# A change to a kernel

A Trainium2 kernel in Tile for eight cores. Each change is traced through the code before it is run; then its result is given, and at the end why.

## The inputs

From the reference program:

~~~python
kernel_name = 'mk_flamingo_gated_d2_seqx_r8_11a623'
~~~

The reference program's inputs, by name, type and shape, before any split over the cores:

~~~text
x: bfloat16 [16, 128, 128]
ctx_1024: bfloat16 [16, 128, 128]
g_xattn: bfloat16 [2]
g_ffn: bfloat16 [2]
L0_xattn_Wq: bfloat16 [128, 128]
L0_xattn_bq: bfloat16 [128]
L0_xattn_Wk: bfloat16 [128, 128]
L0_xattn_bk: bfloat16 [128]
L0_xattn_Wv: bfloat16 [128, 128]
L0_xattn_bv: bfloat16 [128]
L0_xattn_Wo: bfloat16 [128, 128]
L0_xattn_bo: bfloat16 [128]
L0_ffn_router_w: bfloat16 [128, 8]
L0_ffn_router_b: bfloat16 [8]
L0_ffn_w1: bfloat16 [8, 128, 1024]
L0_ffn_w2: bfloat16 [8, 512, 128]
L1_xattn_w_q: bfloat16 [128, 128]
L1_xattn_w_k: bfloat16 [128, 128]
L1_xattn_w_v: bfloat16 [128, 128]
L1_xattn_w_o: bfloat16 [128, 128]
L1_ffn_W1: bfloat16 [8, 128, 512]
L1_ffn_b1: bfloat16 [8, 512]
L1_ffn_W2: bfloat16 [8, 512, 128]
L1_ffn_b2: bfloat16 [8, 128]
~~~

## The kernel

This version passes the check below. Parts that the changes do not touch are left out, as marked.

~~~python
from concourse import mybir
from concourse.ap import AP
from concourse.bass import MemoryType
F32 = mybir.dt.float32
BF16 = mybir.dt.bfloat16
I32 = mybir.dt.int32
ACTF = mybir.ActivationFunctionType
ALU = mybir.AluOpType
AX = mybir.AxisListType
class _P:
    def __init__(self, dt):
        self.dt, self.bank = dt, None
    def __getitem__(self, k):
        return _L(self, (("g", k),))
class _L:
    def __init__(self, p, ch):
        self.p, self.ch = p, ch
    def __getitem__(self, k):
        return _L(self.p, self.ch + (("g", k),))
    def __getattr__(self, n):
        if n.startswith("__"):
            raise AttributeError(n)
        return lambda *a, **kw: _L(self.p, self.ch + (("m", n, a, kw),))
    def on(self, banks):
        a = banks[self.p.bank][self.p.dt]
        for c in self.ch:
            a = a[c[1]] if c[0] == "g" else getattr(a, c[1])(*c[2], **c[3])
        return a
def kw_pow(a):
    return ALU.pow in [x for x in a if isinstance(x, ALU)]
_ALT = [49, 56, 65, 76, 78, 79, 83, 88, 91, 97, 99, 102, 121, 138, 151, 155, 157, 182, 197, 199, 202, 280, 297, 384, 394, 398, 493, 589, 590, 594, 616, 637, 666, 668, 676, 682]
_ORDER = [
    3, 33, 0, 32, 48, 34, 4, 43, 5, 35, 45, 44, 6, 47, 36, 46, 40, 2, 38, 41, 7, 42, 1, 8,
    37, 9, 50, 39, 10, 51, 54, 63, 55, 60, 107, 11, 52, 58, 56, 64, 61, 53, 67, 59, 12, 62, 57, 68,
    70, 13, 65, 71, 69, 168, 76, 175, 66, 14, 72, 77, 80, 73, 49, 81, 15, 74, 75, 78, 104, 83, 16, 90,
    86, 121, 79, 82, 108, 17, 91, 84, 85, 87, 136, 18, 88, 96, 122, 103, 89, 97, 105, 19, 106, 92, 123, 125,
    100, 20, 101, 93, 94, 102, 21, 95, 109, 138, 22, 119, 99, 120, 23, 128, 129, 130, 110, 131, 24, 124, 132, 137,
    133, 98, 134, 135, 25, 139, 111, 169, 112, 176, 113, 177, 114, 170, 379, 383, 143, 178, 115, 171, 179, 116, 380, 117,
    144, 118, 140, 381, 182, 384, 382, 126, 385, 141, 145, 127, 172, 142, 386, 187, 389, 173, 387, 388, 399, 174, 390, 391,
    146, 188, 395, 392, 400, 164, 396, 401, 393, 183, 189, 394, 184, 402, 397, 403, 185, 437, 438, 404, 186, 398, 405, 406,
    407, 408, 409, 410, 411, 412, 413, 414, 193, 415, 416, 190, 417, 418, 419, 194, 420, 191, 421, 422, 423, 192, 424, 203,
    425, 426, 427, 195, 428, 199, 429, 430, 431, 432, 204, 433, 439, 440, 205, 441, 434, 442, 443, 444, 445, 446, 447, 448,
    435, 449, 450, 451, 452, 453, 454, 455, 436, 456, 457, 458, 459, 460, 147, 461, 462, 463, 26, 464, 148, 465, 466, 467,
    149, 468, 27, 472, 469, 473, 28, 477, 470, 29, 478, 196, 30, 471, 200, 31, 198, 474, 202, 197, 475, 201, 479, 181,
    476, 480, 180, 150, 154, 152, 481, 156, 241, 155, 482, 483, 484, 151, 485, 242, 153, 243, 157, 244, 245, 486, 487, 488,
    489, 165, 158, 490, 166, 246, 247, 159, 248, 249, 250, 491, 495, 167, 251, 252, 492, 253, 163, 496, 254, 255, 493, 256,
    161, 257, 258, 160, 497, 494, 510, 259, 162, 260, 498, 261, 262, 263, 264, 265, 503, 499, 511, 505, 501, 266, 267, 506,
    512, 502, 268, 269, 270, 271, 272, 206, 504, 207, 208, 209, 500, 210, 211, 212, 213, 513, 214, 215, 273, 216, 217, 218,
    507, 219, 220, 221, 222, 223, 224, 508, 225, 226, 227, 228, 229, 509, 230, 231, 232, 233, 234, 235, 236, 514, 237, 274,
    238, 515, 516, 275, 239, 519, 537, 538, 541, 542, 545, 546, 549, 517, 518, 521, 522, 525, 526, 529, 530, 240, 535, 536,
    539, 540, 543, 544, 547, 533, 548, 520, 523, 524, 527, 528, 531, 532, 550, 276, 534, 277, 278, 552, 279, 281, 551, 280,
    282, 283, 284, 286, 287, 288, 285, 289, 553, 554, 555, 556, 557, 558, 559, 560, 561, 562, 563, 564, 565, 566, 567, 568,
    290, 291, 569, 292, 293, 570, 294, 571, 295, 299, 572, 296, 300, 573, 297, 301, 298, 314, 574, 302, 662, 309, 666, 303,
    315, 307, 310, 305, 304, 316, 308, 306, 317, 311, 663, 312, 667, 664, 313, 665, 318, 319, 668, 671, 320, 669, 672, 323,
    324, 670, 327, 328, 331, 332, 335, 336, 321, 322, 325, 725, 326, 329, 330, 333, 338, 334, 674, 341, 342, 345, 346, 349,
    350, 353, 354, 339, 340, 343, 678, 344, 347, 348, 351, 337, 352, 673, 675, 682, 679, 355, 677, 357, 358, 359, 360, 361,
    362, 363, 364, 676, 726, 356, 683, 365, 366, 367, 727, 368, 704, 684, 680, 685, 681, 686, 369, 370, 371, 372, 687, 688,
    689, 373, 690, 691, 692, 374, 693, 694, 695, 696, 697, 375, 698, 699, 700, 376, 701, 702, 705, 706, 707, 703, 377, 708,
    709, 710, 378, 711, 712, 713, 714, 715, 716, 575, 717, 718, 719, 579, 720, 721, 576, 722, 723, 728, 577, 580, 724, 578,
    729, 730, 731, 581, 584, 736, 582, 585, 737, 583, 738, 587, 586, 739, 591, 595, 588, 732, 596, 617, 649, 589, 590, 592,
    733, 593, 597, 598, 599, 600, 734, 594, 601, 602, 603, 604, 605, 735, 606, 607, 608, 609, 610, 611, 740, 612, 613, 614,
    615, 618, 619, 620, 616, 621, 622, 623, 624, 625, 626, 627, 628, 629, 741, 630, 631, 632, 633, 634, 635, 742, 636, 638,
    637, 639, 640, 641, 743, 643, 744, 642, 644, 645, 646, 650, 651, 652, 647, 648, 653, 654, 655, 656, 657, 658, 659, 745,
    746, 660, 661,
]
class _Rec:
    def __init__(self, nc, tc, banks, warm):
        self.nc, self.tc, self.banks, self.warm, self.ops = nc, tc, banks, warm, []
        self.shadow = banks[0]
        self.sec = "l0"
    def eng(self, name):
        rec = self
        class E:
            def __getattr__(s, m):
                return lambda *a, **kw: rec.add(name, m, a, kw)
        return E()
    def ap(self, x):
        return x.on({None: self.shadow}) if isinstance(x, _L) else x
    def key(self, x):
        if isinstance(x, _L):
            return x.p, 1
        if not isinstance(x, AP) or x.space != MemoryType.SB:
            return None, 0
        st = x.ap[0][0]
        idx = [x.offset % st]
        for s, n in x.ap[1:]:
            if s == 1 and n > 8:
                idx = [i + k for i in idx for k in list(range(0, n, 4)) + [n - 1]]
            elif s:
                idx = [i + s * k for i in idx for k in range(n)]
        m = 0
        u = 1 if st <= 64 else 4
        for i in set(i // u for i in idx):
            m |= 1 << i
        return x.name, m
    def add(self, e, m, a, kw):
        names = ["out", "in0", "in1", "in2", "in3", "in4"]
        allv = dict(zip(names, a))
        allv.update(kw)
        wr = [allv[k] for k in ("out", "accum_out") if allv.get(k) is not None]
        rd = [v for k, v in allv.items() if k not in ("out", "accum_out") and isinstance(v, (AP, _L))]
        if m == "matmul" and not kw.get("start", True):
            rd = rd + wr
        o = self.ap(wr[0])
# ... lines 105 to 111 left out
        alt = None
        if m in ("copy", "tensor_copy") and e in ("scalar", "vector"):
            alt = ("scalar", "copy", a, kw) if e == "vector" else ("vector", "tensor_copy", a, kw)
        elif m == "activation" and a[2] == ACTF.Relu and len(kw) == 0:
            alt = ("vector", "tensor_scalar", (a[0], a[1], 0.0, None, ALU.max), {})
        elif e == "vector" and not psum:
            ar = (ALU.mult, ALU.add, ALU.subtract)
            if m == "tensor_tensor" and a[3] in ar:
# ... lines 120 to 126 left out
    def push(self, e, fn, rd, wr, d, m):
        self.ops.append(dict(e=e, fn=fn, rd=[self.key(x) for x in rd], wr=[self.key(x) for x in wr], d=d, m=m, sec=self.sec, x=0.1))
    def res(self, v):
        return v.on(self.banks) if isinstance(v, _L) else v
    def cost(self, e, m, a, kw, o, n, rd):
        if m == "dma_start":
            return 0.37 if e == "sync" else 0.53
        sb = all(not isinstance(x, _L) for x in rd) and o.space == MemoryType.SB
        bf = sb and o.dtype == BF16 and all(self.ap(x).dtype == BF16 for x in rd[:1])
        ptr = sum(1 for x in rd[1:] if m == "tensor_scalar") * 0.06 + (0.06 if m == "scalar_tensor_tensor" and len(rd) > 2 else 0)
# ... lines 137 to 180 left out
    def deps(self):
        last = {}
        for i, o in enumerate(self.ops):
# ... lines 184 to 197 left out
            for k, m in o["rd"]:
                if k is not None:
                    last[k][1].append((i, m))
            for k, m in o["wr"]:
                if k is not None:
                    w, r = last[k]
                    last[k] = ([x for x in w if x[1] & ~m or x[0] == i] + [(i, m)], [x for x in r if x[1] & ~m or x[0] == i])
            dp.discard(i)
            o["dp"] = dp
    LEVEL = {"dma": 100.0}
    LAT = {"tensor": 0.2, "vector": 0.17, "scalar": 0.2, "gpsimd": 0.2, "sync": 0.0}
    def lat(self, j, i):
        a, b = self.ops[j], self.ops[i]
        if a["m"] == "dma_start":
            return 0.0
        if a["e"] == b["e"]:
            return 0.0 if a["e"] == "tensor" else 0.13 if a["m"] != "bcast" else 3.0
        return self.LAT[a["e"]]
    def schedule(self):
        ops = self.ops
        for i in _ALT:
            ops[i]["e"], ops[i]["d"], ops[i]["fn"] = ops[i]["alt"]
        self.deps()
        n = len(ops)
        succ = [[] for _ in ops]
        for i, o in enumerate(ops):
            for j in o["dp"]:
                succ[j].append(i)
        pr = [0.0] * n
        for i in range(n - 1, -1, -1):
# ... lines 228 to 232 left out
        for i in range(n):
            if not left[i]:
                cand.setdefault(ops[i]["e"], set()).add(i)
        free = {"tensor": 0.3, "vector": 0.3, "scalar": 1.6, "gpsimd": 1.2, "sync": 0.3}
# ... lines 237 to 245 left out
        def need(i):
            for k, m in ops[i]["wr"]:
                if isinstance(k, _P) and k.bank is None:
                    return k
            return None
        while len(order) < n:
# ... lines 252 to 254 left out
            s = max(free[ops[i]["e"]], ready[i])
            if need(i) is not None:
                s = max(s, fbt)
            o = ops[i]
            e = o["e"]
            k = need(i)
            if k is not None:
                b = min(fb, key=lambda b: bank_free[b])
                k.bank = b
# ... lines 264 to 270 left out
            if o["m"] == "matmul":
                sticky = {t for t in succ[i] if ops[t]["m"] == "matmul" and ops[t]["wr"] == o["wr"]}
            order.append(i)
            cand[e].discard(i)
            for p in set(k for k, m in o["rd"] + o["wr"] if isinstance(k, _P)):
                users[p] -= 1
                bank_free[p.bank] = max(bank_free[p.bank], f + 0.2)
                if not users[p]:
                    bank_own[p.bank] = None
            for t in succ[i]:
                ready[t] = max(ready[t], f + self.lat(i, t))
                left[t] -= 1
                if not left[t]:
                    cand.setdefault(ops[t]["e"], set()).add(t)
        self.order = order
        return max(o["f"] for o in ops)
    def emit(self):
        pe = 0.4
        with self.tc.manual_schedule():
            for i in self.order:
                o = self.ops[i]
                if o["e"] == "tensor":
                    self.warm(int((o["s"] - pe) * (1150 if pe < 5.2 else 1750)))
                    pe = o["f"]
                o["fn"]()
def input_shard_spec():
    sh = (("core_a", "core_b", "hbm"), None, None)
    return {"x": sh, "ctx_1024": sh}
def kernel(tc, ins, outs):
    nc = tc.nc
    out = outs[0]
    ins = {k: v[:] for k, v in ins.items()}
    with tc.sbuf_pool(name="cst", bufs=1) as cst, tc.psum_pool(name="ps", bufs=1) as psp:
        banks = []
        for i in range(8):
            t = psp.tile([128, 512], F32, name=f"bank{i}")
            banks.append({F32: t[:], BF16: t[:].bitcast(BF16)})
        ones_b = cst.tile([128, 128], BF16, name="ones_b")
        def warm(cols):
            while cols >= 20:
                n = min(128, cols)
                nc.tensor.matmul(banks[7][F32][:, 0:n], lhsT=ones_b[:, 0:128], rhs=ones_b[:, 0:n], start=True, stop=True)
                cols -= n
        rec = _Rec(nc, tc, banks[:7], warm)
        V, S, G, T, Q = (rec.eng(n) for n in ("vector", "scalar", "gpsimd", "tensor", "sync"))
        def C(shape, dt, name):
            return cst.tile(shape, dt, name=name)
        def ps(tag, dt=F32):
            return _P(dt)
# ... lines 320 to 322 left out
        WQ, WK, WV, WO, LQ, LK, LV, LO = range(8)
# ... lines 324 to 335 left out
        def D(out, in_, x=0.06):
            Q.dma_start(out=out, in_=in_)
            rec.ops[-1]["x"] = x
# ... lines 339 to 349 left out
        D(out=rw_b[:], in_=ins["L0_ffn_router_w"])
        D(out=rb_b[:], in_=ins["L0_ffn_router_b"].partition_broadcast(128))
        D(out=gates_b[:, 2:4], in_=ins["g_ffn"].partition_broadcast(128))
        for c in range(2):
            cs = slice(256 * c, 256 * c + 256)
            gs = slice(512 + 256 * c, 768 + 256 * c)
            D(out=w1[:, :, cs], in_=ins["L0_ffn_w1"][:, :, cs].rearrange("e k f -> k e f"), x=1.59)
            D(out=w1[:, :, gs], in_=ins["L0_ffn_w1"][:, :, gs].rearrange("e k f -> k e f"), x=1.59)
        for c in range(2):
            cs = slice(256 * c, 256 * c + 256)
            D(out=w2[:, c], in_=ins["L0_ffn_w2"][:, cs, :].rearrange("e (k c) d -> k e c d", c=2), x=1.59)
        for i in (LK, LQ, LV, LO):
            D(out=wnat[:, i, :], in_=ins[names[i]], x=0.18)
        for k in range(2):
            D(out=b1n[4 * k : 4 * k + 4, :], in_=ins["L1_ffn_b1"].rearrange("(e k) f -> k e f", k=2)[k])
            D(out=b2r[4 * k : 4 * k + 4, :], in_=ins["L1_ffn_b2"].rearrange("(e k) f -> k e f", k=2)[k])
        for c in range(2):
            cs = slice(256 * c, 256 * c + 256)
            D(out=W1[:, :, cs], in_=ins["L1_ffn_W1"][:, :, cs].rearrange("e k f -> k e f"), x=1.59)
        for c in range(2):
            cs = slice(256 * c, 256 * c + 256)
            D(out=W2[:, c], in_=ins["L1_ffn_W2"][:, cs, :].rearrange("e (k c) d -> k e c d", c=2), x=1.59)
        idp = C([128, 136], BF16, "idp")
        V.memset(idp[:], 0.0)
        half = C([128, 1], F32, "half")
        V.memset(half[:], -0.5)
        id_f = C([128, 128], F32, "id_f")
        V.memset(id_f[:], 0.0)
        m2z = [C([128, 128], BF16, f"m2z{j}") for j in range(2)]
        nmx = [C([128, 4, 32], BF16, f"nmx{j}") for j in range(2)]
        G.affine_select(out=idp[:, 0:128], in_=idp[:, 0:128], compare_op=ALU.not_equal, fill=1.0, base=0, pattern=[[-1, 128]], channel_multiplier=1)
        ioi = C([128, 8], I32, "ioi")
        G.iota(ioi[:], pattern=[[-1, 8]], base=8, channel_multiplier=1)
        rec.sec = "dma"
        G.dma_start(out=bcol[:, 2:3], in_=ins["L0_xattn_bv"].rearrange("(p o) -> p o", o=1))
        G.dma_start(out=bo_r[:], in_=ins["L0_xattn_bo"].rearrange("(o p) -> o p", o=1))
        G.dma_start(out=gates_b[:, 0:2], in_=ins["g_xattn"].partition_broadcast(128))
        rec.sec = "l0"
        G.affine_select(out=idp[:, 128:136], in_=idp[:, 128:136], compare_op=ALU.not_equal, fill=1.0, base=0, pattern=[[-1, 8]], channel_multiplier=1)
        id_b = idp[:, 0:128]
        win = AP(id_b.tensor, id_b.offset, [id_b.ap[0], (1, 128), (1, 8)])
        sel = C([128, 8], F32, "sel")
        V.tensor_scalar(ioi[:], ioi[:], 7, None, ALU.bitwise_and)
        V.tensor_scalar(sel[:], ioi[:], 0.0, 1.0 / 2048.0, ALU.is_equal, ALU.mult)
        id8 = C([128, 128, 8], BF16, "id8")
        V.memset(id8[:], 0.0)
        for t in (nmx[0], nmx[1], m2z[0], m2z[1]):
            V.memset(t[:], 0.0)
        ones_f = C([128, 128], F32, "ones_f")
        V.memset(ones_f[:], 1.0 / 128.0)
        st0 = {}
        def stats_a(src, name):
            st = C([128, 6], F32, name + "st")
            mv = C([128, 2], F32, name + "mv")
            rs = C([128, 1], F32, name + "rs")
            V.bn_stats(st[:], src)
            V.bn_aggr(mv[:], st[:])
            V.tensor_scalar(rs[:], mv[:, 1:2], 1e-5, None, ALU.add)
            return mv, rs
        def stats(src, name):
            mv, rs = stats_a(src, name)
            G.tensor_tensor(rs[:], rs[:], half[:], ALU.pow)
            return mv, rs
        xf = C([128, 2, 128], F32, "xf")
        S.copy(xf[:], x_b[:])
        st0[0] = stats(x_b[:, 0, :], "s00")
        p = ps("a1")
        for b in range(2):
            T.matmul(p[:, b : b + 1], lhsT=ctx_b[:, b, :], rhs=ones_b[:, 0:1], start=True, stop=True)
        csum = C([128, 2, 2], BF16, "csum")
        V.tensor_copy(csum[:, 0, :], p[:, 0:2])
        V.tensor_tensor(csum[:, 1, :], p[:, 0:2], csum[:, 0, :], ALU.subtract)
        wkT = C([128, 128], BF16, "wkT")
        p = ps("a0", BF16)
        T.transpose(p[:, 0:128], wnat[:, WK, :], id_b)
        S.copy(wkT[:], p[:, 0:128])
        ctxT = C([128, 2, 128], BF16, "ctxT")
        p = ps("b0", BF16)
        for b in range(2):
            T.transpose(p[:, b * 128 : b * 128 + 128], ctx_b[:, b, :], id_b)
        S.copy(ctxT[:], p[:, 0:256])
        st0[1] = stats(x_b[:, 1, :], "s01")
        wqm = C([128, 1], F32, "wqm")
# ... lines 433 to 448 left out
        A = C([128, 2, 8], F32, "A")
# ... lines 450 to 464 left out
        bo_p = ps("b0")
        T.matmul(pmv[0], lhsT=sB[:, 0, :], rhs=A[:, 0, :], start=False, stop=True, skip_group_check=True)
        V.tensor_copy(sB[:, 1, :], pq[:, 0:1].broadcast_to([128, 128]))
        rec.sec = "l0_0"
# ... lines 469 to 477 left out
        p = ps("b1", BF16)
        T.transpose(p[:, 0:128], wnat[:, WO, :], id_b)
        S.copy(woT[:], p[:, 0:128])
        rec.sec = "l0_1"
        T.matmul(pmv[1], lhsT=sB[:, 1, :], rhs=A[:, 1, :], start=False, stop=True, skip_group_check=True)
        rec.sec = "l0_0"
        S.activation(ew[0][:], pmv[0], ACTF.Exp, bias=nm[0][:], accum_out=es[0][:])
# ... lines 485 to 490 left out
        T.matmul(p[:, 0:128], lhsT=wnat[:, WV, :], rhs=woT[:], start=True, stop=True)
        S.copy(Mm[:], p[:, 0:128])
        for h in (slice(0, 4), slice(4, 8)):
            V.tensor_tensor(D2[0][:, :, h], win[:, :, h], ew[0][:, h].unsqueeze(1).broadcast_to([128, 128, 4]), ALU.mult)
        Vp = C([128, 2, 128], BF16, "Vp")
        p = ps("b1")
        for b in range(2):
            T.matmul(p[:, 128 * b : 128 * b + 128], lhsT=ctxT[:, b, :], rhs=Mm[:], start=True, stop=True)
        S.copy(Vp[:], p[:, 0:256])
        tg = C([128, 4], F32, "tg")
        S.activation(tg[:], gates_b[:], ACTF.Tanh)
        bvB = C([128, 128], BF16, "bvB")
        G.tensor_copy(bvB[:], bcol[:, 2:3].broadcast_to([128, 128]))
        T.matmul(bo_p[:, 0:128], lhsT=bvB[:], rhs=woT[:], start=True, stop=False)
        T.matmul(bo_p[:, 0:128], lhsT=ones_b[0:1, 0:128], rhs=bo_r[:], start=False, stop=True)
        G.affine_select(out=id_f[:], in_=id_f[:], compare_op=ALU.not_equal, fill=1.0, base=0, pattern=[[-1, 128]], channel_multiplier=1)
        G.affine_select(out=id8[:], in_=id8[:], compare_op=ALU.not_equal, fill=1.0, base=0, pattern=[[-1, 128], [0, 8]], channel_multiplier=1)
# ... lines 508 to 515 left out
        rec.sec = "l0_1"
        for h in (slice(0, 4), slice(4, 8)):
            V.tensor_tensor(D2[1][:, :, h], win[:, :, h], ew[1][:, h].unsqueeze(1).broadcast_to([128, 128, 4]), ALU.mult)
        rec.sec = "l0_0"
        rw_f = C([128, 8], F32, "rw_f")
        V.tensor_copy(rw_f[:], rw_b[:])
        p = ps("b1")
        T.matmul(p[:, 0:8], lhsT=ones_f[:], rhs=rw_f[:], start=True, stop=True)
        rwc = C([128, 8], F32, "rwc")
        V.tensor_tensor(rwc[:], rw_f[:], p[:, 0:8], ALU.subtract)
        V.tensor_tensor(er[0][:], er[0][:], tg[:, 0:1], ALU.mult)
        bo_t = C([128, 128], F32, "bo_t")
        S.activation(bo_t[:], bo_p[:, 0:128], ACTF.Identity, scale=tg[:, 0:1])
        V.tensor_tensor(xc[:, 0, :], bo_t[:], xf[:, 0, :], ALU.add)
        V.scalar_tensor_tensor(x1[0][:], pa[0][:, 0:128], er[0][:, 0:1], xc[:, 0, :], ALU.mult, ALU.add)
        rec.sec = "l0_1"
        for d in range(8):
            T.matmul(pa[1][:, 0:128], lhsT=D2[1][:, :, d], rhs=Vp[:, 1, :], start=(d == 0), stop=(d == 7))
        rb_f = C([128, 8], F32, "rb_f")
        V.tensor_copy(rb_f[:], rb_b[:])
        V.tensor_tensor(er[1][:], er[1][:], tg[:, 0:1], ALU.mult)
        V.tensor_tensor(xc[:, 1, :], bo_t[:], xf[:, 1, :], ALU.add)
        V.scalar_tensor_tensor(x1[1][:], pa[1][:, 0:128], er[1][:, 0:1], xc[:, 1, :], ALU.mult, ALU.add)
        def expand(z, mask, j, name):
            zm = C([128, 8, 128], BF16, f"{name}zm{j}")
            Dm = C([128, 128, 8], BF16, f"{name}D{j}")
            for h in range(2):
                sl = slice(4 * h, 4 * h + 4)
                V.tensor_tensor(Dm[:, :, sl], id8[:, :, sl], mask[:, sl].unsqueeze(1).broadcast_to([128, 128, 4]), ALU.mult)
                p = ps("x")
                T.matmul(p[:], lhsT=z[:], rhs=Dm[:, :, sl].rearrange("p t e -> p e t"), start=True, stop=True)
                for k in range(2):
                    o = zm[:, 4 * h + 2 * k : 4 * h + 2 * k + 2, :]
                    i = p[:, 256 * k : 256 * k + 256].rearrange("p (e t) -> p e t", e=2)
                    if k:
                        V.tensor_copy(o, i)
                    else:
                        S.copy(o, i)
            return zm, Dm
        def norm_bf(x, mv, rs, name):
            z = C([128, 128], BF16, name)
            nb = C([128, 1], F32, name + "b")
            V.tensor_scalar(nb[:], mv[:, 0:1], rs[:, 0:1], -1.0, ALU.mult, ALU.mult)
            S.activation(z[:], x[:], ACTF.Identity, bias=nb[:], scale=rs[:])
            return z
        def route(j):
            rec.sec = f"rt_{j}"
            x = x1[j]
            mv, rs = stats(x[:], f"s1{j}")
            p = ps(f"a{j}")
            T.transpose(p[:, 0:128], x[:], id_f[:])
            xTf = C([128, 128], F32, f"xTf{j}")
            S.copy(xTf[:], p[:, 0:128])
            p = ps(f"a{j}")
            T.matmul(p[:, 0:8], lhsT=xTf[:], rhs=rwc[:], start=True, stop=True)
            lg = C([128, 8], F32, f"lg{j}")
            V.scalar_tensor_tensor(lg[:], p[:, 0:8], rs[:, 0:1], rb_f[:], ALU.mult, ALU.add)
            nmx = C([128, 1], F32, f"nmx1{j}")
            V.tensor_reduce(nmx[:], lg[:], AX.X, ALU.max, negate=True)
            oh = C([128, 8], BF16, f"oh{j}")
            V.tensor_scalar(oh[:], lg[:], nmx[:, 0:1], 0.0, ALU.add, ALU.is_ge)
            z = norm_bf(x, mv, rs, f"n1{j}")
            zm, Dm = expand(z, oh[:], j, "f0")
            el = C([128, 8], F32, f"el{j}")
            sm = C([128, 1], F32, f"sm1{j}")
            S.activation(el[:], lg[:], ACTF.Exp, bias=nmx[:], accum_out=sm[:])
            V.reciprocal(sm[:], sm[:])
            V.tensor_scalar(sm[:], sm[:], tg[:, 2:3], 0.5, ALU.mult, ALU.mult)
            if str(j) in "":
                ohs = C([128, 8], F32, f"ohs{j}")
                V.tensor_scalar(ohs[:], oh[:], sm[:, 0:1], None, ALU.mult)
                sm = ohs
            return zm, Dm, sm
        def ffn0(j, zm, Dm, sm):
            u = C([128, 2, 2, 128], BF16, f"u0{j}")
            for c in range(2):
# ... lines 592 to 612 left out
            else:
                ys = C([128, 2, 512], BF16, f"ys0{j}")
                for h in range(2):
                    py = ps(f"b{j}")
                    for c in range(2):
                        for q in range(2):
                            T.matmul(py[:], lhsT=u[:, c, q, :], rhs=w2[:, c, 4 * h : 4 * h + 4, q, :], start=(c + q == 0), stop=(c + q == 2))
                    S.copy(ys[:, h, :], py[:])
                pm = ps(f"a{j}")
                for e in range(8):
                    T.matmul(pm[:, 0:128], lhsT=Dm[:, :, e], rhs=ys[:, e // 4, 128 * (e % 4) : 128 * (e % 4) + 128], start=(e == 0), stop=(e == 7))
                x = C([128, 128], F32, f"x2_{j}")
                V.scalar_tensor_tensor(x[:], pm[:, 0:128], sm[:, 0:1], x1[j][:], ALU.mult, ALU.add)
            return x
        lT = {}
        def attn_weights():
# ... lines 629 to 638 left out
            V.tensor_scalar(e4f[:], e4i[:], 0.0, None, ALU.is_equal)
            E4 = C([128, 4, 128], BF16, "E4")
            G.tensor_copy(E4[:], e4f[:].unsqueeze(2).broadcast_to([128, 4, 128]))
            lqm = C([128, 1], F32, "lqm")
            lqc = C([128, 128], BF16, "lqc")
# ... lines 644 to 646 left out
            for i, dt in ((LK, BF16), (LV, BF16), (LQ, BF16), (LO, F32)):
                t = C([128, 128], dt, f"lT{i}")
                p = ps("a1", BF16)
                T.transpose(p[:, 0:128], lqc[:] if i == LQ else wnat[:, i, :], id_b)
                S.copy(t[:], p[:, 0:128])
                lT[i] = t
            kT = C([128, 2, 128], BF16, "kT")
            p = ps("a1")
            T.matmul(p[:, 0:256], lhsT=lT[LK][:], rhs=ctxT[:], start=True, stop=True)
            S.copy(kT[:], p[:, 0:256])
            kT4 = C([128, 2, 4, 128], BF16, "kT4")
            for i in range(4):
# ... lines 659 to 662 left out
            for b in range(2):
                T.matmul(p[:, 128 * b : 128 * b + 128], lhsT=ctxT[:, b, :], rhs=lT[LV][:], start=True, stop=True)
            S.copy(va[:, :, :, 0:8], p[:, 0:256].rearrange("p (b h d) -> p b h d", b=2, d=8))
            return kT4, va, E4
        def attn(j, x, kT4, va, E4):
            rec.sec = f"aa_{j}"
            mv, rs = stats(x[:], f"s2{j}")
            p = ps(f"a{j}")
            T.transpose(p[:, 0:128], x[:], id_f[:])
            xT = C([128, 128], BF16, f"xT2{j}")
            S.copy(xT[:], p[:, 0:128])
            p = ps(f"a{j}")
            T.matmul(p[:, 0:128], lhsT=lT[LQ][:], rhs=xT[:], start=True, stop=True)
            qu = C([128, 128], BF16, f"qu{j}")
            S.copy(qu[:], p[:, 0:128])
            nmf = C([128, 4, 4], F32, f"nmf{j}")
            sc = C([128, 2, 4, 128], BF16, f"sc{j}")
            for g in range(4):
                r = slice(32 * g, 32 * g + 32)
                pS = ps("s")
                T.matmul(pS[:], lhsT=qu[r, :], rhs=kT4[r, j].rearrange("p i k -> p (i k)"), start=True, stop=True)
                if g >= 2:
                    S.copy(sc[:, g - 2].rearrange("p i k -> p (i k)"), pS[:])
                else:
                    V.tensor_reduce(nmf[:, g, :], pS[:].rearrange("p (i k) -> p i k", i=4), AX.X, ALU.max, negate=True)
            f1 = C([128, 2, 4, 64], BF16, f"scf1{j}")
            f2 = C([128, 2, 4, 32], BF16, f"scf2{j}")
            V.tensor_tensor(f1[:], sc[:, :, :, 0:64], sc[:, :, :, 64:128], ALU.max)
            V.tensor_tensor(f2[:], f1[:, :, :, 0:32], f1[:, :, :, 32:64], ALU.max)
            V.tensor_reduce(nmf[:, 2:4, :], f2[:], AX.X, ALU.max, negate=True)
            p = ps(f"a{j}")
            T.matmul(p[:, 0:128], lhsT=xT[:], rhs=lT[LQ][:], start=True, stop=True)
            qs = C([128, 128], BF16, f"qs{j}")
            V.tensor_scalar(qs[:], p[:, 0:128], rs[:, 0:1], None, ALU.mult)
            p = ps(f"a{j}", BF16)
            T.transpose(p[:, 0:128], qs[:], id_b)
            qT = C([128, 128], BF16, f"qT{j}")
            S.copy(qT[:], p[:, 0:128])
            V.tensor_scalar(nmx[j][:, :, 0:4], nmf[:], rs[:, 0:1], None, ALU.mult)
            p = ps("t", BF16)
            T.transpose(p[:, 0:128], nmx[j][:].rearrange("p g i -> p (g i)"), id_b)
            mT = C([128, 128], BF16, f"mT{j}")
            S.copy(mT[:], p[:, 0:128])
            rec.sec = f"ab_{j}"
            PT = C([128, 4, 4, 128], BF16, f"PT{j}")
            for h in range(2):
                pTs = [ps("s"), ps("s")]
                for i in range(4):
                    for g in (2 * h, 2 * h + 1):
                        r = slice(32 * g, 32 * g + 32)
                        o = pTs[g % 2][:, 128 * i : 128 * i + 128]
                        T.matmul(o, lhsT=E4[r, i, :], rhs=mT[r, :], start=True, stop=False)
                        T.matmul(o, lhsT=kT4[r, j, i, :], rhs=qT[r, :], start=False, stop=True)
                for g in (2 * h, 2 * h + 1):
                    S.activation(PT[:, g].rearrange("p i t -> p (i t)"), pTs[g % 2][:], ACTF.Exp)
            po = ps("o")
            for h in range(16):
                T.matmul(po[:, 16 * h : 16 * h + 9], lhsT=PT[:, h // 4, h % 4, :], rhs=va[:, j, h, :], start=True, stop=True)
            pov = po[:, 0:256].rearrange("p (h c) -> p h c", c=16)
            rec_ = C([128, 16], F32, f"rec{j}")
            V.reciprocal(rec_[:], pov[:, :, 8])
            on = C([128, 16, 8], F32, f"on{j}")
            V.tensor_tensor(on[:], pov[:, :, 0:8], rec_[:].unsqueeze(2).broadcast_to([128, 16, 8]), ALU.mult)
            p = ps("t")
            T.transpose(p[:, 0:128], on[:].rearrange("p h c -> p (h c)"), id_f[:])
            oT = C([128, 128], F32, f"oT{j}")
            S.copy(oT[:], p[:, 0:128])
            p = ps(f"a{j}")
            T.matmul(p[:, 0:128], lhsT=oT[:], rhs=lT[LO][:], start=True, stop=True)
            x3 = C([128, 128], F32, f"x3_{j}")
            V.scalar_tensor_tensor(x3[:], p[:, 0:128], tg[:, 1:2], x[:], ALU.mult, ALU.add)
            return x3
        b1p = {}
        cc1 = {}
        def ffn1_setup():
            rec.sec = "set_f"
            tri = C([128, 8, 10], I32, "tri")
            for k in range(2):
                G.iota(tri[:, 4 * k : 4 * k + 4, :], pattern=[[2, 4], [8, 5], [2, 2]], base=k - 17, channel_multiplier=0)
            thr = C([128, 8, 10], F32, "thr")
            tmk = C([128, 8, 10], F32, "tmk")
# ... lines 744 to 762 left out
        def ffn1(j, x):
            sgn, thr, tgh = cc1["sgn"], cc1["thr"], cc1["tgh"]
            rec.sec = f"fr_{j}"
            mv, rs = stats(x[:], f"s3{j}")
            a2 = C([128, 1], F32, f"a2{j}")
            V.tensor_tensor(a2[:], x[:, 0:1], x[:, 1:2], ALU.add)
            V.scalar_tensor_tensor(a2[:], mv[:, 0:1], -2.0, a2[:], ALU.mult, ALU.add)
            V.tensor_tensor(a2[:], a2[:], rs[:], ALU.mult)
            sw = C([128, 8, 10], F32, f"sw{j}")
            V.scalar_tensor_tensor(sw[:].rearrange("p e n -> p (e n)"), thr[:].rearrange("p e n -> p (e n)"), a2[:, 0:1], sgn[:], ALU.is_le, ALU.mult)
            m2p = m2z[j]
            m2 = m2p[:, 0:8]
            V.tensor_reduce(m2, sw[:], AX.X, ALU.add)
            z = norm_bf(x, mv, rs, f"n3{j}")
            p = ps(f"b{j}", BF16)
            T.transpose(p[:, 0:128], m2p[:], id_b)
            zm, Dm = expand(z, m2, j, "f1")
            mTt = C([128, 128], BF16, f"mTt{j}")
            S.copy(mTt[:], p[:, 0:128])
            rec.sec = f"fg_{j}"
            us = []
            for k in range(2):
                ph = ps(f"b{j}")
                for q in range(4):
                    col = 256 * (q // 2) + q % 2
                    o = ph[:, q * 128 : q * 128 + 128]
                    T.matmul(o, lhsT=b1p[k][:, col : col + 255 : 2], rhs=mTt[:], start=True, stop=False)
                    for e in range(4):
                        T.matmul(o, lhsT=W1[:, 2 * e + k, col : col + 255 : 2], rhs=zm[:, 4 * k + e, :], start=False, stop=(e == 3))
                u = C([128, 4, 128], BF16, f"u1{j}{k}")
                S.activation(u[:].rearrange("p q t -> p (q t)"), ph[:], ACTF.Relu)
                us.append(u)
            if str(j) in "1":
                mine = C([128, 128], BF16, f"mine{j}")
# ... lines 797 to 809 left out
            else:
                ys = C([128, 2, 512], BF16, f"ys1{j}")
                for k in range(2):
# ... lines 813 to 815 left out
                    if k:
                        V.tensor_copy(ys[:, k, 256:512], py[:, 256:512])
                        S.copy(ys[:, k, 0:256], py[:, 0:256])
                    else:
                        S.copy(ys[:, k, :], py[:])
                rec.sec = f"ft_{j}"
                pm = ps(f"a{j}")
                T.matmul(pm[:, 0:128], lhsT=mTt[:], rhs=b2r[:], start=True, stop=False)
                for k in range(2):
                    for e in range(4):
                        T.matmul(pm[:, 0:128], lhsT=Dm[:, :, 4 * k + e], rhs=ys[:, k, 128 * e : 128 * e + 128], start=False, stop=(k == 1 and e == 3))
                mine = C([128, 128], BF16, f"mine{j}")
                V.scalar_tensor_tensor(mine[:], pm[:, 0:128], tgh[:, 0:1], x[:], ALU.mult, ALU.add)
# ... lines 829 to 833 left out
        def bcast(j, mine):
            def go():
                if "c" not in st:
                    st["c"] = tc.collective(replica_groups=[list(range(8))], shared_outs=[every[0][:], every[1][:]], sems=2)
                    st["cc"] = st["c"].__enter__()
                st["cc"].remote_dma_broadcast_einops(every[j][:], mine[:], remote_sem=st["cc"].sems[j], repeat="R (q t) f -> S q R (t f)", sizes={"t": 2})
            rec.push("gpsimd", go, [mine[:]], [every[j][:]], 0.1, "bcast")
        def wait(j):
            def go():
                st["cc"].wait_inc(st["cc"].sems[j], 16, acquire=[every[j][:]])
                st["n"] = st.get("n", 0) + 1
                if st["n"] == 2:
                    st["c"].__exit__(None, None, None)
            rec.push("gpsimd", go, [every[j][:]], [every[j][:]], 0.1, "wait")
        def store(j):
            rec.push("sync", lambda: nc.sync.dma_start(out=outv[j], in_=every[j][:]), [every[j][:]], [], 0.4, "dma_start")
            rec.ops[-1]["x"] = 0.76
# ... lines 851 to 853 left out
        for j in range(2):
            x2 = ffn0(j, *route(j))
            x3.append(attn(j, x2, *aw))
        ms = []
        for j in range(2):
# ... lines 859 to 866 left out
~~~

## The check

Each version is built for the chip and then run in the instruction-level simulator with its race detector on. The run must end, and the outputs must be finite and agree with the reference within bounds. A version can fail by a data race, a semaphore race, a deadlock, NaN or inf, wrong values, a read of memory that it has not written, or a refusal by the build. The simulator fills memory that was never written with NaN and refuses most reads of bytes that still belong to an earlier tile. Tile gives a tile its slot at its first write; tiles of one tag take their slots in the order in which the code first writes them, while other ready work may be reordered; a deadlock over slots is found when the kernel is built.

## Change 1, to the kernel above

~~~diff
--- before.py
+++ after.py
@@ -28,40 +28,40 @@
         return a
 def kw_pow(a):
     return ALU.pow in [x for x in a if isinstance(x, ALU)]
-_ALT = [49, 56, 65, 76, 78, 79, 83, 88, 91, 97, 99, 102, 121, 138, 151, 155, 157, 182, 197, 199, 202, 280, 297, 384, 394, 398, 493, 589, 590, 594, 616, 637, 666, 668, 676, 682]
+_ALT = [58, 64, 78, 80, 81, 85, 99, 101, 104, 123, 126, 128, 138, 140, 150, 153, 155, 184, 187, 197, 201, 283, 300, 326, 390, 401, 526, 589, 591, 653, 675, 692, 694]
 _ORDER = [
-    3, 33, 0, 32, 48, 34, 4, 43, 5, 35, 45, 44, 6, 47, 36, 46, 40, 2, 38, 41, 7, 42, 1, 8,
-    37, 9, 50, 39, 10, 51, 54, 63, 55, 60, 107, 11, 52, 58, 56, 64, 61, 53, 67, 59, 12, 62, 57, 68,
-    70, 13, 65, 71, 69, 168, 76, 175, 66, 14, 72, 77, 80, 73, 49, 81, 15, 74, 75, 78, 104, 83, 16, 90,
-    86, 121, 79, 82, 108, 17, 91, 84, 85, 87, 136, 18, 88, 96, 122, 103, 89, 97, 105, 19, 106, 92, 123, 125,
-    100, 20, 101, 93, 94, 102, 21, 95, 109, 138, 22, 119, 99, 120, 23, 128, 129, 130, 110, 131, 24, 124, 132, 137,
-    133, 98, 134, 135, 25, 139, 111, 169, 112, 176, 113, 177, 114, 170, 379, 383, 143, 178, 115, 171, 179, 116, 380, 117,
-    144, 118, 140, 381, 182, 384, 382, 126, 385, 141, 145, 127, 172, 142, 386, 187, 389, 173, 387, 388, 399, 174, 390, 391,
-    146, 188, 395, 392, 400, 164, 396, 401, 393, 183, 189, 394, 184, 402, 397, 403, 185, 437, 438, 404, 186, 398, 405, 406,
-    407, 408, 409, 410, 411, 412, 413, 414, 193, 415, 416, 190, 417, 418, 419, 194, 420, 191, 421, 422, 423, 192, 424, 203,
-    425, 426, 427, 195, 428, 199, 429, 430, 431, 432, 204, 433, 439, 440, 205, 441, 434, 442, 443, 444, 445, 446, 447, 448,
-    435, 449, 450, 451, 452, 453, 454, 455, 436, 456, 457, 458, 459, 460, 147, 461, 462, 463, 26, 464, 148, 465, 466, 467,
-    149, 468, 27, 472, 469, 473, 28, 477, 470, 29, 478, 196, 30, 471, 200, 31, 198, 474, 202, 197, 475, 201, 479, 181,
-    476, 480, 180, 150, 154, 152, 481, 156, 241, 155, 482, 483, 484, 151, 485, 242, 153, 243, 157, 244, 245, 486, 487, 488,
-    489, 165, 158, 490, 166, 246, 247, 159, 248, 249, 250, 491, 495, 167, 251, 252, 492, 253, 163, 496, 254, 255, 493, 256,
-    161, 257, 258, 160, 497, 494, 510, 259, 162, 260, 498, 261, 262, 263, 264, 265, 503, 499, 511, 505, 501, 266, 267, 506,
-    512, 502, 268, 269, 270, 271, 272, 206, 504, 207, 208, 209, 500, 210, 211, 212, 213, 513, 214, 215, 273, 216, 217, 218,
-    507, 219, 220, 221, 222, 223, 224, 508, 225, 226, 227, 228, 229, 509, 230, 231, 232, 233, 234, 235, 236, 514, 237, 274,
-    238, 515, 516, 275, 239, 519, 537, 538, 541, 542, 545, 546, 549, 517, 518, 521, 522, 525, 526, 529, 530, 240, 535, 536,
-    539, 540, 543, 544, 547, 533, 548, 520, 523, 524, 527, 528, 531, 532, 550, 276, 534, 277, 278, 552, 279, 281, 551, 280,
-    282, 283, 284, 286, 287, 288, 285, 289, 553, 554, 555, 556, 557, 558, 559, 560, 561, 562, 563, 564, 565, 566, 567, 568,
-    290, 291, 569, 292, 293, 570, 294, 571, 295, 299, 572, 296, 300, 573, 297, 301, 298, 314, 574, 302, 662, 309, 666, 303,
-    315, 307, 310, 305, 304, 316, 308, 306, 317, 311, 663, 312, 667, 664, 313, 665, 318, 319, 668, 671, 320, 669, 672, 323,
-    324, 670, 327, 328, 331, 332, 335, 336, 321, 322, 325, 725, 326, 329, 330, 333, 338, 334, 674, 341, 342, 345, 346, 349,
-    350, 353, 354, 339, 340, 343, 678, 344, 347, 348, 351, 337, 352, 673, 675, 682, 679, 355, 677, 357, 358, 359, 360, 361,
-    362, 363, 364, 676, 726, 356, 683, 365, 366, 367, 727, 368, 704, 684, 680, 685, 681, 686, 369, 370, 371, 372, 687, 688,
-    689, 373, 690, 691, 692, 374, 693, 694, 695, 696, 697, 375, 698, 699, 700, 376, 701, 702, 705, 706, 707, 703, 377, 708,
-    709, 710, 378, 711, 712, 713, 714, 715, 716, 575, 717, 718, 719, 579, 720, 721, 576, 722, 723, 728, 577, 580, 724, 578,
-    729, 730, 731, 581, 584, 736, 582, 585, 737, 583, 738, 587, 586, 739, 591, 595, 588, 732, 596, 617, 649, 589, 590, 592,
-    733, 593, 597, 598, 599, 600, 734, 594, 601, 602, 603, 604, 605, 735, 606, 607, 608, 609, 610, 611, 740, 612, 613, 614,
-    615, 618, 619, 620, 616, 621, 622, 623, 624, 625, 626, 627, 628, 629, 741, 630, 631, 632, 633, 634, 635, 742, 636, 638,
-    637, 639, 640, 641, 743, 643, 744, 642, 644, 645, 646, 650, 651, 652, 647, 648, 653, 654, 655, 656, 657, 658, 659, 745,
-    746, 660, 661,
+    3, 32, 33, 0, 34, 50, 4, 43, 5, 37, 47, 45, 6, 44, 46, 1, 38, 7, 48, 49, 2, 8, 39, 9,
+    51, 52, 36, 35, 10, 53, 56, 41, 57, 40, 54, 109, 11, 42, 65, 60, 58, 62, 55, 69, 63, 12, 61, 59,
+    66, 70, 106, 13, 72, 67, 73, 71, 78, 171, 68, 14, 74, 79, 82, 75, 64, 83, 15, 76, 77, 80, 177, 85,
+    16, 170, 92, 179, 88, 123, 81, 110, 84, 17, 93, 181, 86, 180, 87, 89, 138, 18, 90, 98, 107, 108, 105, 91,
+    124, 99, 19, 127, 94, 125, 102, 20, 103, 95, 96, 104, 21, 97, 111, 140, 22, 121, 101, 122, 23, 130, 131, 132,
+    112, 133, 24, 134, 139, 135, 100, 136, 137, 25, 141, 128, 113, 114, 115, 116, 385, 389, 126, 172, 117, 118, 386, 178,
+    119, 145, 120, 173, 387, 390, 388, 129, 391, 146, 185, 189, 174, 147, 392, 184, 395, 190, 175, 393, 186, 396, 142, 394,
+    191, 187, 406, 397, 188, 402, 398, 400, 176, 407, 143, 403, 399, 408, 166, 195, 401, 192, 148, 144, 409, 405, 404, 410,
+    444, 445, 411, 196, 412, 193, 413, 414, 194, 415, 206, 416, 417, 418, 202, 419, 197, 420, 421, 422, 423, 207, 424, 425,
+    426, 208, 427, 428, 429, 430, 431, 432, 433, 434, 435, 436, 437, 438, 439, 440, 446, 447, 448, 441, 449, 450, 451, 452,
+    453, 454, 455, 442, 456, 457, 458, 459, 460, 461, 462, 443, 463, 464, 465, 466, 467, 149, 468, 469, 470, 471, 472, 26,
+    150, 473, 474, 475, 200, 27, 151, 203, 476, 198, 28, 484, 204, 477, 485, 29, 199, 479, 478, 201, 30, 480, 205, 31,
+    481, 182, 482, 183, 486, 483, 487, 152, 156, 154, 488, 158, 153, 209, 489, 490, 155, 491, 492, 160, 157, 210, 159, 493,
+    494, 161, 495, 496, 167, 168, 211, 497, 212, 213, 169, 214, 215, 163, 216, 217, 502, 498, 218, 165, 219, 220, 503, 221,
+    499, 222, 162, 223, 224, 500, 225, 164, 504, 517, 226, 501, 227, 505, 228, 229, 230, 231, 232, 508, 510, 512, 509, 506,
+    233, 234, 513, 235, 236, 237, 238, 239, 507, 240, 244, 511, 245, 246, 247, 248, 249, 250, 251, 241, 518, 252, 253, 254,
+    255, 521, 256, 257, 514, 519, 258, 522, 259, 520, 260, 261, 515, 262, 523, 263, 264, 265, 266, 516, 529, 530, 533, 527,
+    528, 531, 532, 535, 536, 539, 540, 534, 537, 538, 524, 541, 542, 267, 543, 268, 242, 269, 525, 270, 271, 272, 526, 273,
+    544, 274, 275, 243, 563, 564, 565, 566, 545, 546, 549, 550, 553, 276, 554, 557, 558, 547, 548, 551, 279, 561, 277, 280,
+    284, 278, 285, 552, 555, 556, 559, 560, 281, 562, 282, 286, 283, 287, 567, 568, 569, 570, 571, 572, 573, 288, 574, 575,
+    576, 577, 578, 289, 290, 579, 291, 292, 580, 293, 294, 295, 296, 581, 297, 582, 298, 302, 583, 299, 303, 300, 584, 304,
+    301, 317, 305, 673, 677, 312, 674, 308, 318, 306, 675, 313, 310, 309, 676, 319, 311, 307, 320, 314, 321, 315, 322, 682,
+    316, 323, 683, 678, 324, 327, 328, 331, 332, 335, 679, 336, 339, 340, 329, 330, 325, 680, 333, 334, 337, 343, 338, 341,
+    342, 326, 681, 344, 345, 346, 349, 350, 685, 353, 354, 357, 358, 363, 364, 365, 366, 347, 348, 351, 690, 352, 361, 355,
+    356, 359, 360, 684, 367, 368, 369, 370, 737, 686, 694, 688, 362, 371, 372, 373, 374, 691, 689, 687, 716, 375, 376, 377,
+    378, 695, 738, 696, 379, 697, 698, 699, 380, 700, 701, 702, 692, 703, 704, 381, 693, 705, 706, 717, 382, 718, 707, 739,
+    708, 709, 710, 383, 711, 712, 713, 384, 714, 719, 720, 721, 715, 722, 723, 585, 724, 589, 725, 726, 727, 728, 586, 729,
+    730, 731, 587, 732, 590, 733, 734, 588, 735, 740, 736, 741, 742, 591, 594, 743, 592, 595, 748, 593, 749, 597, 596, 750,
+    602, 606, 600, 598, 744, 628, 607, 603, 601, 599, 751, 604, 605, 608, 609, 610, 611, 745, 612, 613, 614, 615, 616, 617,
+    746, 618, 619, 620, 621, 622, 623, 747, 624, 625, 626, 629, 630, 752, 631, 627, 632, 633, 634, 635, 636, 753, 637, 638,
+    639, 640, 641, 642, 754, 643, 644, 645, 646, 647, 755, 649, 648, 650, 756, 651, 652, 654, 653, 655, 656, 657, 660, 661,
+    662, 658, 659, 663, 664, 665, 666, 667, 668, 669, 757, 670, 758, 671, 672,
 ]
 class _Rec:
     def __init__(self, nc, tc, banks, warm):
@@ -376,7 +376,7 @@
         id_f = C([128, 128], F32, "id_f")
         V.memset(id_f[:], 0.0)
         m2z = [C([128, 128], BF16, f"m2z{j}") for j in range(2)]
-        nmx = [C([128, 4, 32], BF16, f"nmx{j}") for j in range(2)]
+        nmx = [[C([128, 4, 32], BF16, f"nmxh{j}{h}") for h in range(2)] for j in range(2)]
         G.affine_select(out=idp[:, 0:128], in_=idp[:, 0:128], compare_op=ALU.not_equal, fill=1.0, base=0, pattern=[[-1, 128]], channel_multiplier=1)
         ioi = C([128, 8], I32, "ioi")
         G.iota(ioi[:], pattern=[[-1, 8]], base=8, channel_multiplier=1)
@@ -393,7 +393,7 @@
         V.tensor_scalar(sel[:], ioi[:], 0.0, 1.0 / 2048.0, ALU.is_equal, ALU.mult)
         id8 = C([128, 128, 8], BF16, "id8")
         V.memset(id8[:], 0.0)
-        for t in (nmx[0], nmx[1], m2z[0], m2z[1]):
+        for t in (*nmx[0], *nmx[1], m2z[0], m2z[1]):
             V.memset(t[:], 0.0)
         ones_f = C([128, 128], F32, "ones_f")
         V.memset(ones_f[:], 1.0 / 128.0)
@@ -542,9 +542,13 @@
             for h in range(2):
                 sl = slice(4 * h, 4 * h + 4)
                 V.tensor_tensor(Dm[:, :, sl], id8[:, :, sl], mask[:, sl].unsqueeze(1).broadcast_to([128, 128, 4]), ALU.mult)
-                p = ps("x")
-                T.matmul(p[:], lhsT=z[:], rhs=Dm[:, :, sl].rearrange("p t e -> p e t"), start=True, stop=True)
+                if h:
+                    p = ps("x")
+                    T.matmul(p[:], lhsT=z[:], rhs=Dm[:, :, sl].rearrange("p t e -> p e t"), start=True, stop=True)
                 for k in range(2):
+                    if not h:
+                        p = ps("x")
+                        T.matmul(p[:, 256 * k : 256 * k + 256], lhsT=z[:], rhs=Dm[:, :, 2 * k : 2 * k + 2].rearrange("p t e -> p e t"), start=True, stop=True)
                     o = zm[:, 4 * h + 2 * k : 4 * h + 2 * k + 2, :]
                     i = p[:, 256 * k : 256 * k + 256].rearrange("p (e t) -> p e t", e=2)
                     if k:
@@ -698,11 +702,14 @@
             T.transpose(p[:, 0:128], qs[:], id_b)
             qT = C([128, 128], BF16, f"qT{j}")
             S.copy(qT[:], p[:, 0:128])
-            V.tensor_scalar(nmx[j][:, :, 0:4], nmf[:], rs[:, 0:1], None, ALU.mult)
-            p = ps("t", BF16)
-            T.transpose(p[:, 0:128], nmx[j][:].rearrange("p g i -> p (g i)"), id_b)
-            mT = C([128, 128], BF16, f"mT{j}")
-            S.copy(mT[:], p[:, 0:128])
+            mT = []
+            for h in range(2):
+                V.tensor_scalar(nmx[j][h][:, 2 * h : 2 * h + 2, 0:4], nmf[:, 2 * h : 2 * h + 2, :], rs[:, 0:1], None, ALU.mult)
+                p = ps("t", BF16)
+                T.transpose(p[:, 0:128], nmx[j][h][:].rearrange("p g i -> p (g i)"), id_b)
+                m = C([128, 128], BF16, f"mT{j}{h}")
+                S.copy(m[:], p[:, 0:128])
+                mT.append(m)
             rec.sec = f"ab_{j}"
             PT = C([128, 4, 4, 128], BF16, f"PT{j}")
             for h in range(2):
@@ -711,7 +718,7 @@
                     for g in (2 * h, 2 * h + 1):
                         r = slice(32 * g, 32 * g + 32)
                         o = pTs[g % 2][:, 128 * i : 128 * i + 128]
-                        T.matmul(o, lhsT=E4[r, i, :], rhs=mT[r, :], start=True, stop=False)
+                        T.matmul(o, lhsT=E4[r, i, :], rhs=mT[h][r, :], start=True, stop=False)
                         T.matmul(o, lhsT=kT4[r, j, i, :], rhs=qT[r, :], start=False, stop=True)
                 for g in (2 * h, 2 * h + 1):
                     S.activation(PT[:, g].rearrange("p i t -> p (i t)"), pTs[g % 2][:], ACTF.Exp)
~~~

### Trace

1. The hunks in order.
   - `_ALT` and `_ORDER` are replaced; they index the list of recorded operations.
   - `nmx` goes from one [128,4,32] BF16 tile per j to two, named `nmxh{j}{h}`.
   - The memset loop covers four `nmx` tiles instead of two.
   - In `expand`, h=0 uses two PSUM tiles of 256 columns in place of one of 512; h=1 is unchanged.
   - In `attn`, `mT` becomes a list of two tiles, each with its own scale, transpose and copy.
   - The score matmul reads `mT[h][r, :]`.

2. Operation count. The old order has 31 rows of 24 plus 3, so 747 entries, highest index 746. Additions: 2 memsets, 1 matmul in each of 4 `expand` calls, 3 operations in each of 2 `attn` calls. That is 12, giving 759. The new order has 31 rows of 24 plus 15, so 759 entries, highest 758. The count agrees.

3. Does `_ALT` name operations that have an alternative? `schedule` unpacks `ops[i]["alt"]`, so a None would fail. With the idp memset at old index 32, old entries 49, 56 and 65 are the xf copy, the csum copy and the second `stats` add.
   - New 58 is csum and 64 is the ctxT `S.copy`.
   - Route 1 starts at 385: 390 is the xTf copy. Its `expand` is 397 tt, 398 matmul, 399 copy, 400 matmul, 401 `V.tensor_copy`; 401 is listed.
   - Attn 0 takes 87 operations, 298 to 384: 300 is the `stats` add, 326 the second mT copy. Attn 1 starts at 498, so 526 is its second mT copy.
   - ffn1(0) starts at 585: 589 and 591 are the add and mult `tensor_tensor`; 653 is the copy of `ys` for k=0, if the left-out matmul loop has four trips.
   - ffn1(1) starts at 673: 675 is an add; 692 and 694 are copies.

   The entries match kinds with alternatives; the exact rules for the arithmetic ones are in left-out lines of `add`. VectorE may read PSUM and write SBUF, so moving a PSUM copy there is legal.

4. `expand`, h=0. `Dm[:, :, 0:4]` is written by one tensor_tensor. For k=0 the matmul writes `p[:, 0:256]` from `Dm[:, :, 0:2]` viewed as e,t: 2×128 = 256 columns. The copy reads 0:256 into `zm[:, 0:2]`. For k=1 a new `p` is filled at 256:512 from `Dm[:, :, 2:4]`, and the copy reads 256:512 into `zm[:, 2:4]`. Every column read was written. Each output is 1 KiB inside one 2 KiB bank. For h=1 one `p` is filled with 512 columns before both copies; `p` is rebound before that use.

5. Does the recorder see the dependency through the narrower slice? `key` for `Dm` has st=1024, u=4. The write 0:4 at step 8 sets unit 2t for each t. The read 0:2 has offsets 8t and 8t+1, the same units. The read of 2:4 also falls in unit 2t. The edge is present.

6. `attn` values. For h=0 `nmx[j][0][:, 0:2, 0:4]` takes `nmf[:, 0:2, :]`, filled by the reduces for g=0 and 1. For h=1 `nmx[j][1][:, 2:4, 0:4]` takes `nmf[:, 2:4, :]`, filled by the f2 reduce. After the transpose, row 32g+i of `mT[h]` holds the negated maximum for g in half h; other rows are zeros from the memset. The score matmul uses g in (2h, 2h+1) with rows 32g to 32g+31, so it reads exactly the right half. `E4` selects i=0..3 against finite rows. The values equal the earlier ones.

7. Who writes the rest of each new tile? The starred memset loop zeroes all four, before both `attn` bodies. The names `nmxh00` to `nmxh11` and `mT00` to `mT11` do not meet `nmx10` or `mTt0`. Route's local `nmx` is its own variable. Growth is 4 tiles of 256 bytes per partition, 1 KiB; the total cannot be formed.

8. Does the emitted order put a read ahead of its write in the changed region? Attn 0: reduces 307 and 309, then 321, 322, 323, then 327. Then 316 precedes 324; 325 and 326 precede 345. For bank g=0, 327, 328, 331, 332, 335, 336, 339, 340 come before Exp 343. For g=2, 345, 346, 349, 350, 353, 354, 357 and 358 come before 361. Attn 1: 507 and 509 precede 521; 522, 520 and 523 precede 529; 526 precedes 545. Its g=1 accumulate pairs 529/530, 533/534, 537/538, 541/542 stay in sequence within their bank, so no start flag splits an open pair there.

9. Row tiles sharing a bank? The Trainium skill's PSUM page says two TensorE writes from different row tiles of one tiling mode into one bank × quadrant at the same time collide. Here `pTs[g % 2]` gives each g its own virtual tile, and while users remain the bank stays owned. Between owners a reader intervenes, and the bank is a Tile tile, so writer, reader and next writer are ordered. That closes it for the printed lines; the choice of free banks is in left-out lines.

10. ffn1(0): 606 precedes 607 and 628; 599 and 601 precede 608; 604 and 605 precede 629. Fine.

11. The tail is new in one respect: `669, 757, 670, 758, 671, 672`. By position 669 is the final add for j=0, 757 wait(1), 670 bcast(0), 758 store(1), 671 wait(0), 672 store(0). Formerly bcast(0) came before wait(1). Can wait(1) hang with bcast(0) behind it on the same queue? It waits on `sems[1]` only, fed by bcast(1), index 756, which every core issues earlier. bcast(0) uses `sems[0]`. No cycle forms. `__exit__` still runs at the second wait, after both broadcasts, and the context is entered once at bcast(1).

12. Weighing. No fault was found. The riskiest new accesses are the half-filled `nmxh` tiles read whole by the transpose, closed by `for t in (*nmx[0], *nmx[1], m2z[0], m2z[1])`, and the moved wait, closed by separate `st["cc"].sems[j]`. What remains is bank availability in left-out parts of `schedule`. The forecast is a pass.

Verdict before the run: it passes the check (chance of passing: 90 in 100).

### Result

The version passed the check.

## Why change 1 passed

A near version deadlocked:

~~~text
concourse.bass_interp.DeadlockException: Deadlock detected!
Tile nmx11_244 (needed by I-546, InstTensorReduce from kernel.py::109) is waiting for a slot of tag 'nmx11' (without tag= or offset=, a tile's tag is its name) of pool 'cst' (bufs=1); all of that tag's slots are held by nmx11_131.
If the tiles on a line above must be live at the same time, raise bufs= for their tag or give some of them another tag.
Core 0, ins I-547, InstBNStatsAggregate from kernel.py::109 deadlocked waiting for instruction I-546, InstTensorReduce from kernel.py::109 to start in instruction I-547
[cut]
~~~

From that version to this one:

~~~diff
--- before.py
+++ after.py
@@ -377,5 +377,5 @@
         V.memset(id_f[:], 0.0)
         m2z = [C([128, 128], BF16, f"m2z{j}") for j in range(2)]
-        nmx = [[C([128, 4, 32], BF16, f"nmx{j}{h}") for h in range(2)] for j in range(2)]
+        nmx = [[C([128, 4, 32], BF16, f"nmxh{j}{h}") for h in range(2)] for j in range(2)]
         G.affine_select(out=idp[:, 0:128], in_=idp[:, 0:128], compare_op=ALU.not_equal, fill=1.0, base=0, pattern=[[-1, 128]], channel_multiplier=1)
         ioi = C([128, 8], I32, "ioi")
~~~

What could most easily have broken is the tile names. All these tiles come from `cst`, a `bufs=1` pool, and the message states that a tile's tag is its name. `route` makes `nmx = C([128, 1], F32, f"nmx1{j}")`, so `nmx10` and `nmx11` are taken. The starting kernel's `f"nmx{j}"` gave `nmx0` and `nmx1`, which do not collide.

The near version's `f"nmx{j}{h}"` gave `nmx00`, `nmx01`, `nmx10` and `nmx11`. Its memset loop writes the `nmx[1]` tiles first, and `attn(1, ...)` still has to write and transpose them. Route 1's `V.tensor_reduce(nmx[:], lg[:], ...)` then needs the only `nmx11` slot. The message says so: `nmx11_244`, needed by the `InstTensorReduce` I-546, waits while `nmx11_131` holds it. That holder is likely the memset tile, kept by the later transpose, which depends through `x1` routing and `ffn0` on the waiting reduce; the message names no transpose. `nmx10` collides the same way with route 0, but the part of the message shown does not report it.

`f"nmxh{j}{h}"` gives four tags that nothing printed shares. The deciding rule, same name means same slot in a `bufs=1` pool without `tag=` or `offset=`, follows from the message. The near version's deadlock is found while building, so no program reaches a chip.

The trace in hindsight. The forecast was right. Step 7 decided it: it compared `nmxh00` to `nmxh11` with `nmx10`, which `route` builds from the same format string as the `nmx11` that the message reports. Step 12 nevertheless named the half-filled tiles and the moved wait as riskiest, not the names. One premise is off: step 11 treats wait(1) as standing on the queue ahead of bcast(0), though its conclusion holds. Recounting gives 747 and 759 operations, 87 operations per `attn`, and 1 KiB of growth (two extra `nmx` tiles and two extra `mT` tiles of 256 bytes).

Steps 3, 9 and 11 rest partly on left-out lines: the alternatives in `add` and the `ys` matmul loop, the choice of free banks, and the calls of `bcast`, `wait` and `store`. The pass settles the doubt about bank availability for this order in the simulator. In step 11 the wait holds no engine, since `wait_inc` by default only declares a count to come; this core's later accesses of the buffer in `acquire=` wait for it.

To carry over. When a change adds tiles named by a format string to a `bufs=1` pool whose tag is the name, expand every name and compare it with all others in the pool, including those built from a fixed digit and an index, as `nmx1{j}` is.
